# A change to a kernel

A Trainium2 kernel in raw Bass. Each change is traced through the code before it is run; then its result is given, and at the end why.

## The inputs

The reference program's inputs, by name, type and shape:

~~~text
L0_attn_hidden_states: float32 [4, 1024, 256]
L0_attn_q_w: float32 [256, 2048]
L0_attn_k_w: float32 [256, 2048]
L0_attn_v_w: float32 [256, 2048]
L0_attn_q_conv_w: float32 [2048, 4]
L0_attn_k_conv_w: float32 [2048, 4]
L0_attn_v_conv_w: float32 [2048, 4]
L0_attn_f_w1: float32 [256, 128]
L0_attn_f_w2: float32 [128, 2048]
L0_attn_b_w: float32 [256, 16]
L0_attn_A_log: float32 [16]
L0_attn_dt_bias: float32 [2048]
L0_attn_g_w1: float32 [256, 128]
L0_attn_g_w2: float32 [128, 2048]
L0_attn_g_b2: float32 [2048]
L0_attn_o_norm_w: float32 [128]
L0_attn_o_w: float32 [2048, 256]
L0_ffn_Wr: float32 [16, 256]
L0_ffn_bias: float32 [16]
L0_ffn_Wg: float32 [16, 256, 128]
L0_ffn_Wu: float32 [16, 256, 128]
L0_ffn_Wd: float32 [16, 128, 256]
L0_ffn_sWg: float32 [256, 128]
L0_ffn_sWu: float32 [256, 128]
L0_ffn_sWd: float32 [128, 256]
~~~

## The kernel

This version passes the check below. Parts that the changes do not touch are left out, as marked.

~~~python
from contextlib import ExitStack
import numpy as np
import concourse.bass as bass
from concourse import mybir
FP = mybir.dt.float32
U32 = mybir.dt.uint32
ALU = mybir.AluOpType
ACT = mybir.ActivationFunctionType
B, T, D = 4, 1024, 256
H, DK = 16, 128
P = 128
KT = D // P
NCH = T // P
TAPS = 4
HALO = TAPS - 1
W = P + HALO
LEVELS = 7
HALF = P // 2
PRIMED = 1
E = 16
I = 128
EPS_NORM, EPS_L2, EPS_TOPK, EPS_LN = 1e-5, 1e-6, 1e-9, 1e-5
def build(nc, a, out):
    ctx = ExitStack()
    with ctx:
        def sb(name, shape, dt=FP):
            return ctx.enter_context(nc.sbuf_tensor(name, shape, dt))
        def ps(name):
            return ctx.enter_context(nc.psum_tensor(name, [P, 512], FP))
        def sem(name):
            return ctx.enter_context(nc.semaphore(name))
        def sems(name, n):
            return [sem(f"{name}{k}") for k in range(n)]
        XT = KT * (NCH + 1) * B * W
        XF = NCH * B * P
        arena = sb("arena", [P, XT + 2 * XF])
        xT = arena[:, 0:XT].rearrange("p (k c b w) -> p k c b w", k=KT, c=NCH + 1, b=B)
# ... lines 38 to 42 left out
        ow = sb("ow", [P, H, D])
        wqkv = sb("wqkv", [P, 3, KT, DK])
# ... lines 45 to 52 left out
        ident = sb("ident", [P, P])
        ones = sb("ones", [P, 1])
# ... lines 55 to 57 left out
        qkd = sb("qkd", [P, 4, B, P])
        pre = sb("pre", [P, 2, B, P])
        sq = sb("sq", [P, 2, B, P])
        fsp = sb("fsp", [P, 4, B, P])
        FQ = sb("FQ", [P, 2, B, P])
        KR = sb("KR", [P, B, P])
        PB = sb("PB", [P, B * (P - 1)])
        NT = sb("NT", [P, LEVELS, B, P])
        XL = sb("XL", [P, LEVELS, B, P])
        TM = sb("TM", [P, B, P])
        TT = sb("TT", [P, B, P])
        AT = sb("AT", [P, B, P])
        R = sb("R", [P, B, P])
        U = sb("U", [P, B, P])
        KRt = sb("KRt", [P, B, P])
        S = sb("S", [P, B, P])
        gt = sb("gt", [P, B, P])
        G = sb("G", [P, B, P])
# ... lines 76 to 81 stand in the diff
        flatN = NT[:].rearrange("p l b n -> p (l b n)")
        flatZ = XL[:].rearrange("p l b n -> p (l b n)")
        xn = flatN[:, 0:1024].rearrange("p (b n) -> p b n", b=B)
# ... lines 85 to 88 left out
        hw = [qkd[:, s] for s in range(2)]
        hT = [qkd[:, 2 + s] for s in range(2)]
# ... lines 91 to 100 left out
        top, topi, topf = (AT[:, 2, 8 * B * x:8 * B * (x + 1)].rearrange("p (b n) -> p b n", b=B) for x in range(3))
# ... lines 102 to 105 left out
        wsel = AT[:, 1, 0:2 * B * E].rearrange("p (x b e) -> p x b e", x=2, b=B)
        wexp = sb("wexp", [P, E + 1, B])
        pj = ctx.enter_context(nc.psum_tensor("pj", [P, 2, 2, 512], FP))
        b4, b5, b6, b7 = ps("b4"), ps("b5"), ps("b6"), ps("b7")
        pair = [pj[:, n].rearrange("p a (x w) -> p (a x) w", x=2) for n in range(2)]
        xnat = pre[:].rearrange("p a b n -> p (a b n)").rearrange("p (b n) -> p b n", b=B)
# ... lines 112 to 118 stand in the diff
            v = ap.rearrange("p b (m two n) -> p b m two n", two=2, n=n)
            return v[:, :, :, 0, :], v[:, :, :, 1, :]
        def part(bank, lo, n):
            return bank[:, lo:lo + B * HALF].rearrange("p (b m n) -> p b m n", b=B, n=n)
        s_const = sem("s_const")
        s_chain = {k: sem(f"s_chain_{k}") for k in ("pool", "dve", "act")}
        s_ld = sem("s_ld")
        s_xin, s_xtr, s_xcp, s_xtc, s_xfm, s_xfc = (sem(n) for n in ("s_xin", "s_xtr", "s_xcp", "s_xtc", "s_xfm", "s_xfc"))
        s_bm, s_bc, s_apm = sem("s_bm"), sem("s_bc"), sem("s_apm")
        w_loaded = sems("w_loaded", 5)
        proj_done = sems("proj_done", 5)
        tap_done = sems("tap_done", 3)
        conv_step = sems("conv_step", 3)
# ... lines 132 to 143 stand in the diff
        lvl_upd = sem("lvl_upd")
# ... lines 145 to 151 stand in the diff
            sem(n) for n in ("g_done", "o2_done", "osum_mm", "ms_done", "ms_eps", "ms_pow", "r_ready", "out_mm", "acc_done"))
        m_w = sem("m_w")
        (m_x, m_y, m_st, m_ag, m_ep, m_rs, m_x1, m_tr, m_xT, m_lg, m_lb, m_mx, m_nm, m_ex, m_de, m_rc, m_pr, m_tp, m_ti, m_tf,
         m_ts, m_te, m_tr2, m_tw, m_s0, m_s1, m_we, m_seed, m_fin, m_s2, m_st2, m_ag2, m_ep2, m_rs2, m_yo, m_out) = (
            sem(n) for n in ("m_x m_y m_st m_ag m_ep m_rs m_x1 m_tr m_xT m_lg m_lb m_mx m_nm m_ex m_de m_rc m_pr m_tp m_ti m_tf "
                             "m_ts m_te m_tr2 m_tw m_s0 m_s1 m_we m_seed m_fin m_s2 m_st2 m_ag2 m_ep2 m_rs2 m_yo m_out").split())
        gu_mm, silu_e, h_e, ht_mm, ht_e, dn_mm = (sem(n) for n in ("gu_mm", "silu_e", "h_e", "ht_mm", "ht_e", "dn_mm"))
        def wait(eng, s, value):
# ... lines 160 to 167 stand in the diff
                with eng.Fori(0, NCH - 1) as c:
                    body(h * NCH + c, h, c, h, c + 1)
                body(h * NCH + (NCH - 1), h, NCH - 1, h + 1, 0)
        def bcast(ap, shape):
            return ap.to_broadcast(shape)
        block = ctx.enter_context(nc.Block())
# ... lines 174 to 180 stand in the diff
            for dst, src in (
                (convw[:, 0, 0:H], a["q_conv_w"].rearrange("(h p) t -> p h t", p=P)),
                (convw[:, 1, 0:H], a["k_conv_w"].rearrange("(h p) t -> p h t", p=P)),
# ... lines 184 to 188 left out
                (ow[:], a["o_w"].rearrange("(h p) n -> p h n", p=P)),
                (wrn, a["Wr"]),
                (R[:, 0:2], a["f_w1"].rearrange("(k p) n -> p k n", p=P)),
# ... lines 192 to 194 left out
            ):
                sp.dma_start(dst, src, allow_slow_non_contiguous=True).then_inc(s_ld, 16)
                n += 1
            def weights(h, prev):
                for x, name in enumerate(("q_w", "k_w", "v_w")):
                    wait(sp, proj_done[x], prev)
                    sp.dma_start(wqkv[:, x], a[name].rearrange("(k p) (h n) -> p k h n", p=P, n=DK)[:, :, h, :]
                                 ).then_inc(w_loaded[x], 16)
                for x, (dst, name) in enumerate(((wf2, "f_w2"), (wg2, "g_w2"))):
                    wait(sp, proj_done[3 + x], prev)
                    sp.dma_start(dst[:], a[name].rearrange("p (h n) -> p h n", n=DK)[:, h, :]).then_inc(w_loaded[3 + x], 16)
# ... lines 206 to 226 left out
            def store(g):
                sp.wait_ge(m_yo, (g + 1) * B)
                sp.dma_start(odst[:, g], yo).then_inc(m_out, 16)
# ... lines 230 to 234 left out
            sp.wait_ge(m_out, PRIMED + 16 * NCH)
        @block.gpsimd
        def _(pool):
# ... lines 238 to 250 left out
            link(nc.gpsimd.affine_select(out=ident[:], in_=ident[:], compare_op=ALU.not_equal, fill=1.0, base=0,
                                         pattern=[[-1, P]], channel_multiplier=1))
            for l in range(LEVELS):
                n = 1 << l
                m = HALF // n
                v = mask[:, l].rearrange("p (m n) -> p m n", n=n)
                link(nc.gpsimd.affine_select(out=v, in_=v, compare_op=ALU.is_ge, fill=0.0, base=0,
                                             pattern=[[-2 * n, m], [0, n]], channel_multiplier=1))
# ... lines 259 to 273 stand in the diff
                                        ).then_inc(inv_done, 1)
                pool.wait_ge(inv_done, j + 1)
                wait(pool, cur_done, j)
                nc.gpsimd.tensor_tensor(nxt[:, 0], sinv[:, 1], beta[:, h, c, :], ALU.mult).then_inc(nxt1, 1)
                nc.gpsimd.tensor_tensor(nxt[:, 3], sinv[:, 0], sinv[:, 0], ALU.mult)
                nc.gpsimd.tensor_copy(nxt[:, 2], sinv[:, 0])
                pool.wait_ge(nxt1, j + 1)
                nc.gpsimd.tensor_tensor(nxt[:, 1], nxt[:, 0], sinv[:, 1], ALU.mult).then_inc(nxt_done, 1)
            def stage_a_keep(j, h, c):
# ... lines 283 to 293 stand in the diff
            def blocks(l):
                if l == 0:
# ... lines 296 to 307 stand in the diff
                    if l:
                        pool.wait_ge(blk_done, upto(l - 1, i))
                    nc.gpsimd.tensor_tensor(blocks(l + 1), pl[:, :, 0], pl[:, :, 1], ALU.mult).then_inc(blk_done, 1)
                    pool.wait_ge(lvl_mm, upto(l, i))
                    if l == 0:
                        pool.wait_ge(init_done, i + 1)
                    else:
                        pool.wait_ge(lvl_upd, upto(l - 1, i))
                    kl, _ = halves(KR[:], n)
                    kl = kl.rearrange("p b m n -> p (b m) n")
                    nc.gpsimd.tensor_tensor(kl, kl, bcast(pl[:, :, 1:2], [P, B * HALF // n, n]), ALU.mult)
# ... lines 319 to 329 stand in the diff
                nc.gpsimd.tensor_tensor(rr[:, 2], rr[:, 1], cur[:, 2], ALU.mult).then_inc(r_ready, 1)
            over_quads(pool, prologue, body)
# ... lines 332 to 337 left out
        def _(act):
# ... lines 339 to 342 left out
            nc.scalar.activation(negA[:, 0:H], b4[:, 0:H], ACT.Exp).then_inc(s_chain["act"], 1)
            act.wait_ge(s_chain["act"], 1)
            nc.scalar.mul(negA[:, 0:H], negA[:, 0:H], -1.0).then_inc(s_chain["act"], 1)
            nc.scalar.copy(wrT[:], b4[:, 64:64 + KT * E].rearrange("p (k e) -> p k e", k=KT)).then_inc(s_chain["act"], 1)
            nc.scalar.mul(ow[:], ow[:], onw[:]).then_inc(s_chain["act"], 1)
            act.wait_ge(s_chain["act"], 4)
            with act.Fori(0, NCH) as c:
                act.wait_ge(s_xtr, c + 1)
                act.wait_ge(s_bm, PRIMED + c)
                nc.scalar.copy(xs, pj[:, 0].rearrange("p a n -> p (a n)")).then_inc(s_xcp, 1)
                act.wait_ge(s_xfm, c + 1)
                nc.scalar.copy(xf[:, c], b5[:])
                nc.scalar.copy(xg[:, c], b6[:]).then_inc(s_xfc, 1)
                act.wait_ge(s_bm, PRIMED + c + 1)
                nc.scalar.activation(beta[:, 0:H, c, :].rearrange("p h b -> p b h"),
                                     b7[:, 0:B * H].rearrange("p (b h) -> p b h", b=B), ACT.Sigmoid).then_inc(s_bc, 1)
            def tap(x, j, h):
                act.wait_ge(proj_done[x], j + 1)
                if x == 2:
                    act.wait_ge(silu_done[0], j + 1)
                elif x == 0:
                    wait(act, silu_done[2], j)
                else:
                    wait(act, silu_done[1], j)
                nc.scalar.activation(pre[:, x % 2], pair[x % 2][:, :, 0:P], ACT.Copy, scale=convw[:, x, h, 0:1]
                                     ).then_inc(tap_done[x], 1)
            def silu(x, j):
# ... lines 370 to 375 stand in the diff
                wait(act, sums_done, j)
                if x == 0:
                    wait(act, osum_mm, PRIMED + j - 1)
                nc.scalar.activation(sq[:, x], qkd[:, x], ACT.Square).then_inc(sq_done[x], 1)
            def f_start(j, h):
                act.wait_ge(proj_done[3], j + 1)
                wait(act, f_sum, j)
                f = quad(bank_f)
                nc.scalar.activation(fsp[:, 1], f, ACT.Abs, bias=dtb[:, bass.ds(h, 1)]).then_inc(f_abs, 1)
                nc.scalar.activation(fsp[:, 0], f, ACT.Relu, bias=dtb[:, bass.ds(h, 1)]).then_inc(f_relu, 1)
            def f_e(j):
                act.wait_ge(f_abs, j + 1)
# ... lines 388 to 393 stand in the diff
                wait(act, lvl_upd, upto(0, j - 1))
                wait(act, blk_done, upto(0, j - 1))
                nc.scalar.activation(qkd[:, 3], fsp[:, 3], ACT.Exp, scale=negA[:, bass.ds(h, 1)]).then_inc(d_exp, 1)
            def gate(j, h):
                act.wait_ge(proj_done[4], j + 1)
                wait(act, g_done, j)
                nc.scalar.activation(gt[:], quad(bank_g), ACT.Tanh, bias=gb2h[:, bass.ds(h, 1)], scale=0.5).then_inc(gate_done, 1)
            def prologue(j, h, c):
# ... lines 402 to 407 left out
                silu(0, j)
                square(0, j)
                tap(2, j, h)
                silu(1, j)
                square(1, j)
                silu(2, j)
# ... lines 414 to 445 stand in the diff
            over_quads(act, prologue, body)
            with act.Fori(0, NCH) as g:
                act.wait_ge(m_tr, g + 1)
                nc.scalar.copy(x1T, pj[:, 0].rearrange("p a n -> p (a n)").rearrange("p (k n) -> p k n", k=KT)).then_inc(m_xT, 1)
# ... lines 450 to 457 left out
                with act.Fori(0, E // 2) as e2:
                    for s in range(2):
# ... lines 460 to 464 left out
                        nc.scalar.copy(hT[s], quad(b4)).then_inc(ht_e, 1)
                act.wait_ge(ht_mm, PRIMED + n0 + E + 1)
                nc.scalar.copy(hT[0], quad(b4)).then_inc(ht_e, 1)
        @block.vector
        def _(dve):
            with dve.Fori(0, NCH) as c:
                dve.wait_ge(s_xcp, PRIMED + c + 1)
# ... lines 472 to 476 left out
            def conv(x, j, h, taps=range(1, TAPS)):
                src = pair[x % 2]
                for t in taps:
                    if t == 1:
                        dve.wait_ge(tap_done[x], j + 1)
                    else:
                        dve.wait_ge(conv_step[x], 2 * j + t - 1)
                    nc.vector.scalar_tensor_tensor(
                        pre[:, x % 2], src[:, :, t:t + P], convw[:, x, h, t:t + 1], pre[:, x % 2], ALU.mult, ALU.add
                    ).then_inc(conv_done[x] if t == HALO else conv_step[x], 1)
            def f_low(j):
# ... lines 488 to 496 stand in the diff
                f_low(j)
                conv(0, j, h)
# ... lines 499 to 504 stand in the diff
                    n = 1 << l
                    pp = quad(b4).rearrange("p b (x m n) -> p b x m n", x=2, n=n)
                    mk = bcast(mask[:, l].rearrange("p (m n) -> p m n", n=n).unsqueeze(1), [P, B, HALF // n, n])
                    dve.wait_ge(lvl_mm, upto(l, i))
                    if l == 0:
                        dve.wait_ge(at_init, i + 1)
                    else:
                        dve.wait_ge(qk_done, upto(l - 1, i))
                    _, right = halves(NT[:, l], n)
                    nc.vector.tensor_tensor(right, pp[:, :, 0], mk, ALU.mult).then_inc(kk_done, 1)
                    _, right = halves(AT[:], n)
                    nc.vector.copy_predicated(right, mk.bitcast(U32), pp[:, :, 1]).then_inc(qk_done, 1)
                def x_scale(l):
# ... lines 518 to 596 stand in the diff
                dve.wait_ge(s_mm, i + 1)
                dve.wait_ge(lvl_upd, upto(6, i))
# ... lines 599 to 614 stand in the diff
                    if b % 2:
                        ins.then_inc(acc_done, 1)
# ... lines 617 to 620 left out
            def normed(src, dst, st, ag, ep, rs, done, g):
                for b in range(B):
                    nc.vector.bn_stats(stats[:, b], src[:, b]).then_inc(st, 1)
# ... lines 624 to 628 left out
                nc.vector.tensor_scalar(rstd[:], mv[:, :, 1], EPS_LN, None, ALU.add).then_inc(ep, 1)
# ... lines 630 to 633 left out
            with dve.Fori(0, NCH) as g:
                dve.wait_ge(m_x, 16 * (g + 1))
                dve.wait_ge(m_seed, PRIMED + g)
                dve.wait_ge(acc_done, PRIMED + 2 * H * NCH)
                nc.vector.tensor_tensor(x1[:], xn[:], acc[:, g], ALU.add).then_inc(m_y, 1)
# ... lines 639 to 641 left out
                nc.vector.tensor_tensor(logit, b4[:, 0:B * E].rearrange("p (b e) -> p b e", b=B),
                                        bcast(rbias[:].unsqueeze(1), [P, B, E]), ALU.add).then_inc(m_lb, 1)
# ... lines 644 to 646 left out
                nc.vector.tensor_scalar(nmax[:], nmax[:], -1.0, None, ALU.mult).then_inc(m_nm, 1)
# ... lines 648 to 650 left out
                nc.vector.tensor_tensor(logit, logit, bcast(den[:, 1].unsqueeze(2), [P, B, E]), ALU.mult).then_inc(m_pr, 1)
# ... lines 652 to 661 left out
                nc.vector.tensor_tensor(tsum[:], top[:, :, 0], top[:, :, 1], ALU.add).then_inc(m_ts, 1)
                dve.wait_ge(m_ts, g + 1)
                nc.vector.tensor_scalar(tsum[:], tsum[:], EPS_TOPK, None, ALU.add).then_inc(m_te, 1)
# ... lines 665 to 667 left out
                nc.vector.tensor_tensor(tw[:], top[:, :, 0:2], bcast(tsum[:].unsqueeze(2), [P, B, 2]), ALU.mult).then_inc(m_tw, 1)
                dve.wait_ge(m_tw, g + 1)
                dve.wait_ge(m_tf, g + 1)
                for x, s in ((0, m_s0), (1, m_s1)):
                    for b in range(B):
                        nc.vector.tensor_scalar(wsel[:, x, b], iot[:], topf[:, b, x:x + 1], tw[:, b, x:x + 1],
                                                ALU.is_equal, ALU.mult).then_inc(s, 1)
                dve.wait_ge(m_s0, B * (g + 1))
                dve.wait_ge(m_s1, B * (g + 1))
                nc.vector.tensor_tensor(wexp[:, 0:E].rearrange("p e b -> p b e"), wsel[:, 0], wsel[:, 1], ALU.add).then_inc(m_we, 1)
# ... lines 678 to 696 left out
                dve.wait_ge(m_out, PRIMED + 16 * g)
                for half in range(2):
                    ins = nc.vector.tensor_copy(yo[:, 2 * half:2 * half + 2].rearrange("p b n -> p (b n)"), (b5, b6)[half][:])
                ins.then_inc(m_s2, 1)
                dve.wait_ge(m_s2, PRIMED + g + 1)
                normed(yo, yo, m_st2, m_ag2, m_ep2, m_rs2, m_yo, g)
        @block.tensor
        def _(pe):
            def mm(o, l, r, start=True, stop=True, **kw):
                return nc.tensor.matmul(o, l, r, start=start, stop=stop, **kw)
# ... lines 707 to 713 left out
            with pe.Fori(0, NCH) as c:
                pe.wait_ge(s_xin, 16 * (c + 1))
                pe.wait_ge(s_xcp, PRIMED + c)
# ... lines 717 to 720 left out
                pe.wait_ge(s_xcp, PRIMED + c + 1)
                pe.wait_ge(s_xfc, PRIMED + c)
                for bank, w in ((b5, 0), (b6, 2)):
                    for k in range(KT):
                        ins = mm(bank[:], R[:, w + k], xs[:, k * 512:(k + 1) * 512], start=(k == 0), stop=(k == KT - 1))
                ins.then_inc(s_xfm, 1)
                pe.wait_ge(s_bc, PRIMED + c)
                pe.wait_ge(s_xtc, c + 1)
                for b in range(B):
                    for k in range(KT):
                        ins = mm(b7[:, b * H:(b + 1) * H], xs[:, k * 512 + b * P:k * 512 + (b + 1) * P], bw[:, k],
                                 start=(k == 0), stop=(k == KT - 1))
# ... lines 733 to 769 stand in the diff
                proj(1, j, h, c)
# ... lines 771 to 776 stand in the diff
                    n = 1 << l
# ... lines 778 to 784 stand in the diff
                    right = FQ[:].rearrange("p x b (m two n) -> p x b m two n", two=2, n=n)[:, :, :, :, 1, :]
                    for b in range(B):
                        ins = mm(quad(b4)[:, b], KR[:, b], right[:, :, b])
                    ins.then_inc(lvl_mm, 1)
                def x_(l):
# ... lines 790 to 800 stand in the diff
                    ins.then_inc(x_mm, 1)
# ... lines 802 to 821 stand in the diff
                        pe.wait_ge(x_done, upto(l, i))
                        _, right = halves(TT[:], 1 << l)
# ... lines 824 to 848 stand in the diff
                t_(2)
# ... lines 850 to 858 stand in the diff
                t_(4)
                proj(2, j, hn, cn, (0,))
                tt_(4)
                x_(5)
# ... lines 863 to 903 stand in the diff
            with pe.Fori(0, NCH) as g:
                pe.wait_ge(m_x1, B * (g + 1))
                for k in range(KT):
                    for b in range(B):
                        ins = nc.tensor.transpose(pj[:, 0, k, b * P:(b + 1) * P], x1[:, b, k * P:(k + 1) * P], ident[:])
                ins.then_inc(m_tr, 1)
                pe.wait_ge(m_s2, PRIMED + g)
                for half in range(2):
                    ins = mm((b5, b6)[half][:], ident[:], x1[:, 2 * half:2 * half + 2].rearrange("p b n -> p (b n)"),
                             start=True, stop=False, skip_group_check=True)
                ins.then_inc(m_seed, 1)
# ... lines 915 to 970 left out
~~~

## The check

Each version is built for the chip and then run in the instruction-level simulator with its race detector on. The run must end, and the outputs must be finite and agree with the reference within bounds. A version can fail by a data race, a semaphore race, a deadlock, NaN or inf, wrong values, a read of memory that it has not written, or a refusal by the build. The simulator fills memory that was never written with NaN and refuses most reads of bytes that still belong to an earlier tile. The race detector takes semaphore waits and drains, with what follows from them, as order. Queue order serves between TensorE's matmuls and transposes, except in the row-tile case below; on another engine it does not order a compute instruction's write after an earlier compute instruction's read, whatever the distance. It also counts as data races, when nothing orders them, two engines on one PSUM bank and 32-partition quadrant, reads included; two matmuls from different row tiles of one tiling mode into one bank and quadrant; and two Pool instructions in which different Q7 cores both read or both write the same 16 partitions, the cores being counted from each operand's start partition. A wait on an engine's compute instruction covers its earlier compute instructions. Most reads of SBUF or PSUM bytes last written under another tensor's name are refused, padding included.

## Change 1, to the kernel above

~~~diff
--- before.py
+++ after.py
@@ -76,6 +76,7 @@
         onesrow, alog = KRt[0:1, 0], KRt[0:1, 1, 0:H]
         nxt = sb("nxt", [P, 4, B])
         cur = sb("cur", [P, 4, B])
+        qk = sb("qk", [P, B])
         ssum = sb("ssum", [P, 2, B])
         sinv = sb("sinv", [P, 2, B])
         rr = sb("rr", [P, 3, B])
@@ -112,7 +113,8 @@
         xs = fsp[:, 0:2].rearrange("p a b n -> p (a b n)")
         gu = pair
         bank_f, bank_g = pj[:, 1, 0], pj[:, 1, 1]
-        sums_qk = pj[:, 0, 0, 0:2 * B].rearrange("p (x b) -> p x b", x=2)
+        sums_qk = bank_f[:, 0:3 * B].rearrange("p (x b) -> p x b", x=3)
+        sums_o = bank_f[:, 3 * B:4 * B]
         def quad(bank):
             return bank[:, 0:512].rearrange("p (b n) -> p b n", b=B)
         def halves(ap, n):
@@ -132,12 +134,14 @@
         conv_done = sems("conv_done", 3)
         silu_done = sems("silu_done", 3)
         sq_done = sems("sq_done", 2)
+        qk_prod = sem("qk_prod")
         sums_done, sums_read, inv_done, nxt1, nxt_done, cur_done = (
             sem(n) for n in ("sums_done", "sums_read", "inv_done", "nxt1", "nxt_done", "cur_done"))
+        cur_beta = sem("cur_beta")
         f_abs, f_relu, f_exp, f_ln, f_w1, f_sub, f_add, f_sum, d_exp, d_done, gate_done = (
             sem(n) for n in ("f_abs", "f_relu", "f_exp", "f_ln", "f_w1", "f_sub", "f_add", "f_sum", "d_exp", "d_done", "gate_done"))
-        init_done, tt_init, diag_done, vt_done, at_init, vp_done = (
-            sem(n) for n in ("init_done", "tt_init", "diag_done", "vt_done", "at_init", "vp_done"))
+        init_done, tm_init, tt_init, vt_done, at_init, vp_done = (
+            sem(n) for n in ("init_done", "tm_init", "tt_init", "vt_done", "at_init", "vp_done"))
         x_mm, x_done, t_mm, t_add, kr_init = (sem(n) for n in ("x_mm", "x_done", "t_mm", "t_add", "kr_init"))
         lvl_mm = sem("lvl_mm")
         blk_done = sem("blk_done")
@@ -145,7 +149,7 @@
         kk_done = sem("kk_done")
         qk_done = sem("qk_done")
         tt_mm = sem("tt_mm")
-        tt_ready = sem("tt_ready")
+        tt_copied = sem("tt_copied")
         krt_mm, krt_done, y_mm, r_done, u_mm, u_done, o_mm, s_mm, s_done = (
             sem(n) for n in ("krt_mm", "krt_done", "y_mm", "r_done", "u_mm", "u_done", "o_mm", "s_mm", "s_done"))
         g_done, o2_done, osum_mm, ms_done, ms_eps, ms_pow, r_ready, out_mm, acc_done = (
@@ -160,8 +164,8 @@
             if isinstance(value, int) and value <= 0:
                 return
             eng.wait_ge(s, value)
-        def upto(l, i, first=0, last=LEVELS - 1):
-            return i * (last - first + 1) + (l - first + 1)
+        def upto(l, i, levels=LEVELS):
+            return i * levels + (l + 1)
         def over_quads(eng, stage_a, body):
             stage_a(0, 0, 0)
             with eng.Fori(0, H) as h:
@@ -174,7 +178,7 @@
         names = ("q", "k", "v")
         @block.sync
         def _(sp):
-            for s in (o_mm, r_ready, acc_done, s_done, o2_done, osum_mm, s_bm, s_xcp, s_xfc, s_bc, m_seed, m_s2, m_out,
+            for s in (o_mm, r_ready, acc_done, s_done, o2_done, osum_mm, ms_done, s_bm, s_xcp, s_xfc, s_bc, m_seed, m_s2, m_out,
                       h_e, ht_e, ht_mm):
                 sp.sem_inc(s, PRIMED)
             n = 0
@@ -259,15 +263,17 @@
                 link(nc.gpsimd.affine_select(out=v, in_=v, compare_op=ALU.is_ge, fill=0.0, base=n - 1,
                                              pattern=[[2 * n, m], [0, n]], channel_multiplier=-1))
             nc.gpsimd.memset(acc[:], 0.0).then_inc(s_const, 1)
-            def stage_a(j, h, c):
-                pool.wait_ge(f_w1, j + 1)
-                nc.gpsimd.tensor_tensor(fsp[:, 3], fsp[:, 1], fsp[:, 3], ALU.subtract).then_inc(f_sub, 1)
+            def softplus_add(j):
                 pool.wait_ge(f_relu, j + 1)
                 pool.wait_ge(f_sub, j + 1)
                 nc.gpsimd.tensor_tensor(fsp[:, 3], fsp[:, 3], fsp[:, 0], ALU.add).then_inc(f_add, 1)
+            def softplus_sum(j):
                 pool.wait_ge(f_add, j + 1)
                 pool.wait_ge(f_ln, j + 1)
                 nc.gpsimd.tensor_tensor(fsp[:, 3], fsp[:, 3], fsp[:, 2], ALU.add).then_inc(f_sum, 1)
+            def stage_a_prod(j):
+                pool.wait_ge(silu_done[1], j + 1)
+                nc.gpsimd.tensor_tensor(fsp[:, 2], qkd[:, 0], qkd[:, 1], ALU.mult).then_inc(qk_prod, 1)
             def stage_a_cols(j, h, c):
                 pool.wait_ge(sums_read, j + 1)
                 nc.gpsimd.tensor_tensor(sinv[:], ssum[:], mhalf[:, 0:2 * B].rearrange("p (x b) -> p x b", x=2), ALU.pow
@@ -283,11 +289,20 @@
                 pool.wait_ge(d_exp, j + 1)
                 nc.gpsimd.tensor_tensor(qkd[:, 3, :, 0], qkd[:, 3, :, 0], bcast(keep[:, bass.ds(c, 1)], [P, B]), ALU.mult
                                         ).then_inc(d_done, 1)
+            def init(j):
+                pool.wait_ge(silu_done[1], j + 1)
+                pool.wait_ge(d_done, j + 1)
+                pool.wait_ge(o_mm, PRIMED + j)
+                nc.gpsimd.tensor_tensor(FQ[:, 0], qkd[:, 1], qkd[:, 3], ALU.mult)
+                nc.gpsimd.tensor_tensor(FQ[:, 1], qkd[:, 0], qkd[:, 3], ALU.mult).then_inc(init_done, 1)
             def prologue(j, h, c):
                 pool.wait_ge(s_bc, PRIMED + NCH)
-                stage_a(j, h, c)
+                softplus_add(j)
+                softplus_sum(j)
                 stage_a_keep(j, h, c)
+                stage_a_prod(j)
                 stage_a_cols(j, h, c)
+                init(j)
             off = [0]
             for l in range(LEVELS):
                 off.append(off[-1] + B * (HALF >> l))
@@ -296,12 +311,6 @@
                     return qkd[:, 3].rearrange("p b n -> p (b n)")
                 return PB[:, off[l - 1]:off[l]]
             def body(i, h, c, hn, cn):
-                pool.wait_ge(silu_done[1], i + 1)
-                pool.wait_ge(o_mm, PRIMED + i)
-                pool.wait_ge(d_done, i + 1)
-                nc.gpsimd.tensor_tensor(FQ[:, 0], qkd[:, 1], qkd[:, 3], ALU.mult)
-                pool.wait_ge(silu_done[0], i + 1)
-                nc.gpsimd.tensor_tensor(FQ[:, 1], qkd[:, 0], qkd[:, 3], ALU.mult).then_inc(init_done, 1)
                 for l in range(LEVELS):
                     n = 1 << l
                     pl = blocks(l).rearrange("p (m two) -> p m two", two=2)
@@ -319,11 +328,15 @@
                     fr = FQ[:].rearrange("p x b (m two n) -> p x (b m) two n", two=2, n=n)[:, :, :, 1, :]
                     nc.gpsimd.tensor_tensor(fr, fr, bcast(pl[:, :, 0:1].unsqueeze(1), [P, 2, B * HALF // n, n]), ALU.mult
                                             ).then_inc(lvl_upd, 1)
-                    if l == 1:
-                        stage_a(i + 1, hn, cn)
+                    if l == 2:
+                        softplus_add(i + 1)
                     if l == 3:
+                        softplus_sum(i + 1)
+                    if l == 5:
                         stage_a_keep(i + 1, hn, cn)
+                stage_a_prod(i + 1)
                 stage_a_cols(i + 1, hn, cn)
+                init(i + 1)
                 pool.wait_ge(ms_eps, i + 1)
                 nc.gpsimd.tensor_tensor(rr[:, 1], rr[:, 0], mhalf[:, 0:B], ALU.pow).then_inc(ms_pow, 1)
                 pool.wait_ge(ms_pow, i + 1)
@@ -370,6 +383,7 @@
                 act.wait_ge(conv_done[x], j + 1)
                 wait(act, init_done, j)
                 wait(act, vt_done, j)
+                wait(act, qk_prod, j)
                 nc.scalar.activation(qkd[:, x], pre[:, x % 2], ACT.Silu).then_inc(silu_done[x], 1)
             def square(x, j):
                 act.wait_ge(silu_done[x], j + 1)
@@ -388,6 +402,7 @@
                 nc.scalar.activation(fsp[:, 1], fsp[:, 1], ACT.Exp, scale=-1.0).then_inc(f_exp, 1)
             def f_l(j):
                 act.wait_ge(f_exp, j + 1)
+                wait(act, sums_done, j)
                 nc.scalar.activation(fsp[:, 2], fsp[:, 1], ACT.Ln, bias=1.0).then_inc(f_ln, 1)
             def f_d(j, h):
                 act.wait_ge(f_sum, j + 1)
@@ -414,32 +429,23 @@
                 gate(j, h)
             def body(i, h, c, hn, cn):
                 j = i + 1
-                def tt(l):
-                    act.wait_ge(tt_mm, upto(l, i))
-                    nc.scalar.copy(TT[:], quad(b7)).then_inc(tt_ready, 1)
                 f_start(j, hn)
-                tt(0)
                 f_e(j)
-                tt(1)
                 f_l(j)
                 tap(0, j, hn)
-                tt(2)
                 f_d(j, hn)
-                tt(3)
                 tap(1, j, hn)
                 silu(0, j)
-                tt(4)
                 square(0, j)
-                tt(5)
                 silu(1, j)
                 square(1, j)
                 tap(2, j, hn)
                 act.wait_ge(krt_mm, i + 1)
                 nc.scalar.copy(KRt[:], quad(b4)).then_inc(krt_done, 1)
-                silu(2, j)
                 act.wait_ge(u_mm, i + 1)
                 nc.scalar.copy(U[:], quad(b5)).then_inc(u_done, 1)
-                act.wait_ge(g_done, i + 1)
+                silu(2, j)
+                act.wait_ge(o_mm, PRIMED + i + 1)
                 act.wait_ge(sums_done, j + 1)
                 nc.scalar.activation(sq[:, 0], quad(b6), ACT.Square).then_inc(o2_done, 1)
                 gate(j, hn)
@@ -488,9 +494,12 @@
                 dve.wait_ge(f_exp, j + 1)
                 wait(dve, d_exp, j)
                 nc.vector.tensor_scalar(fsp[:, 3], fsp[:, 1], 1.0, 1.0, ALU.add, ALU.subtract).then_inc(f_w1, 1)
+                dve.wait_ge(f_w1, j + 1)
+                nc.vector.tensor_tensor(fsp[:, 3], fsp[:, 1], fsp[:, 3], ALU.subtract).then_inc(f_sub, 1)
             def sums(j):
                 dve.wait_ge(sums_done, j + 1)
                 wait(dve, nxt_done, j)
+                nc.vector.tensor_copy(qk[:], sums_qk[:, 2])
                 nc.vector.tensor_scalar(ssum[:, 1], sums_qk[:, 1], EPS_L2, None, ALU.add)
                 nc.vector.tensor_scalar(ssum[:, 0], sums_qk[:, 0], EPS_L2, float(DK), ALU.add, ALU.mult).then_inc(sums_read, 1)
             def prologue(j, h, c):
@@ -499,6 +508,29 @@
                 conv(1, j, h)
                 conv(2, j, h)
                 sums(j)
+                init_k(j)
+                init_t(j)
+                init_cols(j)
+                init_rest(j)
+            def init_k(j):
+                dve.wait_ge(silu_done[1], j + 1)
+                wait(dve, krt_mm, j)
+                nc.vector.tensor_copy(KR[:], qkd[:, 1]).then_inc(kr_init, 1)
+                nc.vector.tensor_copy(TM[:], bcast(ident[:].unsqueeze(1), [P, B, P])).then_inc(tm_init, 1)
+            def init_t(j):
+                wait(dve, u_mm, j)
+                nc.vector.tensor_copy(TT[:], bcast(ident[:].unsqueeze(1), [P, B, P])).then_inc(tt_init, 1)
+            def init_cols(j):
+                dve.wait_ge(nxt_done, j + 1)
+                nc.vector.tensor_copy(cur[:, 0], nxt[:, 0])
+                nc.vector.tensor_scalar(cur[:, 1], nxt[:, 1], -1.0, None, ALU.mult).then_inc(cur_beta, 1)
+            def init_rest(j):
+                dve.wait_ge(vt_done, j + 1)
+                dve.wait_ge(cur_beta, j + 1)
+                nc.vector.tensor_tensor(R[:], quad(b7), bcast(cur[:, 0].unsqueeze(2), [P, B, P]), ALU.mult).then_inc(vp_done, 1)
+                dve.wait_ge(sums_read, j + 1)
+                nc.vector.tensor_tensor(AT[:], bcast(ident[:].unsqueeze(1), [P, B, P]), bcast(qk[:].unsqueeze(2), [P, B, P]),
+                                        ALU.mult).then_inc(at_init, 1)
             def body(i, h, c, hn, cn):
                 j = i + 1
                 def level(l):
@@ -518,79 +550,81 @@
                     n = 1 << l
                     dve.wait_ge(x_mm, upto(l, i))
                     left, _ = halves(XL[:, l], n)
-                    src = halves(quad(b5), n)[0] if l == 0 else part(b5, 0, n)
-                    nc.vector.tensor_tensor(left, src,
+                    x = halves(quad(b5), n)[0] if l == 0 else part(b5, 0, n)
+                    nc.vector.tensor_tensor(left, x,
                                             bcast(cur[:, 1].unsqueeze(2).unsqueeze(3), [P, B, HALF // n, n]),
                                             ALU.mult).then_inc(x_done, 1)
                 def add_t(l):
                     n = 1 << l
                     left, _ = halves(TM[:], n)
                     if l == 0:
+                        dve.wait_ge(tm_init, i + 1)
                         dve.wait_ge(x_done, upto(0, i))
-                        dve.wait_ge(tt_init, i + 1)
                         new, _ = halves(XL[:, 0], n)
                     else:
-                        dve.wait_ge(t_mm, upto(l, i, 1, LEVELS - 2))
-                        dve.wait_ge(t_add, upto(l - 1, i, 0, LEVELS - 2))
+                        dve.wait_ge(t_mm, i * (LEVELS - 2) + l)
+                        dve.wait_ge(t_add, upto(l - 1, i, LEVELS - 1))
                         new = part(b6, 0, n)
                     nc.vector.tensor_tensor(left, left, new, ALU.add).then_inc(t_add, 1)
-                def add_tt():
-                    dve.wait_ge(tt_mm, upto(6, i))
-                    dve.wait_ge(tt_ready, upto(5, i))
-                    _, right = halves(TT[:], HALF)
-                    nc.vector.tensor_tensor(right, right, part(b7, 0, HALF), ALU.add).then_inc(tt_ready, 1)
-                dve.wait_ge(o_mm, PRIMED + i)
-                dve.wait_ge(silu_done[1], i + 1)
-                nc.vector.tensor_copy(KR[:], qkd[:, 1]).then_inc(kr_init, 1)
-                nc.vector.tensor_copy(TM[:], bcast(ident[:].unsqueeze(1), [P, B, P])).then_inc(tt_init, 1)
+                def copy_tt(l):
+                    n = 1 << l
+                    dve.wait_ge(tt_mm, upto(l, i))
+                    if l == 0:
+                        dve.wait_ge(tt_init, i + 1)
+                    else:
+                        dve.wait_ge(tt_copied, upto(l - 1, i))
+                    _, right = halves(TT[:], n)
+                    if l < LEVELS - 1:
+                        _, new = halves(quad(b7), n)
+                        nc.vector.tensor_copy(right, new).then_inc(tt_copied, 1)
+                    else:
+                        nc.vector.tensor_tensor(right, right, part(b7, 0, n), ALU.add).then_inc(tt_copied, 1)
                 dve.wait_ge(nxt_done, i + 1)
                 dve.wait_ge(r_ready, PRIMED + i)
-                nc.vector.tensor_copy(cur[:, 0], nxt[:, 0])
-                nc.vector.tensor_scalar(cur[:, 1], nxt[:, 1], -1.0, None, ALU.mult)
                 nc.vector.tensor_scalar(cur[:, 2], nxt[:, 2], 0.5, None, ALU.mult)
                 nc.vector.tensor_scalar(cur[:, 3], nxt[:, 3], 1.0 / DK, None, ALU.mult).then_inc(cur_done, 1)
-                dve.wait_ge(diag_done, i + 1)
-                nc.vector.tensor_tensor(AT[:], quad(b7), bcast(ident[:].unsqueeze(1), [P, B, P]), ALU.mult).then_inc(at_init, 1)
-                dve.wait_ge(vt_done, i + 1)
-                dve.wait_ge(cur_done, i + 1)
-                nc.vector.tensor_tensor(R[:], quad(b5), bcast(cur[:, 0].unsqueeze(2), [P, B, P]), ALU.mult).then_inc(vp_done, 1)
                 level(0)
-                level(1)
                 x_scale(0)
                 add_t(0)
+                level(1)
+                copy_tt(0)
+                x_scale(1)
+                level(2)
+                add_t(1)
                 f_low(j)
-                x_scale(1)
-                add_t(1)
-                level(2)
-                conv(0, j, hn, (1,))
+                copy_tt(1)
                 x_scale(2)
                 level(3)
                 add_t(2)
-                conv(0, j, hn, (2,))
+                conv(0, j, hn, (1, 2))
+                copy_tt(2)
                 x_scale(3)
+                level(4)
+                add_t(3)
                 conv(0, j, hn, (3,))
-                add_t(3)
-                level(4)
-                conv(1, j, hn, (1,))
+                copy_tt(3)
                 x_scale(4)
                 level(5)
                 add_t(4)
-                conv(1, j, hn, (2,))
+                conv(1, j, hn, (1, 2))
+                copy_tt(4)
                 x_scale(5)
                 level(6)
                 add_t(5)
                 conv(1, j, hn, (3,))
+                copy_tt(5)
                 x_scale(6)
-                conv(2, j, hn, (1,))
-                add_tt()
-                conv(2, j, hn, (2,))
                 dve.wait_ge(y_mm, i + 1)
                 dve.wait_ge(vp_done, i + 1)
                 for b in range(B):
                     ins = nc.vector.scalar_tensor_tensor(R[:, b], quad(b4)[:, b], cur[:, 1, b:b + 1], R[:, b], ALU.mult, ALU.add)
                 ins.then_inc(r_done, 1)
-                conv(2, j, hn, (3,))
+                copy_tt(6)
+                conv(2, j, hn)
                 sums(j)
+                init_k(j)
+                init_t(j)
+                init_cols(j)
                 dve.wait_ge(o_mm, PRIMED + i + 1)
                 dve.wait_ge(gate_done, i + 1)
                 nc.vector.scalar_tensor_tensor(G[:], gt[:], 1.0, quad(b6), ALU.add, ALU.mult).then_inc(g_done, 1)
@@ -599,16 +633,18 @@
                 dve.wait_ge(blk_done, upto(6, i))
                 p128 = PB[:, B * (P - 2):B * (P - 1)]
                 for b in range(B):
-                    ins = nc.vector.scalar_tensor_tensor(S[:, b], S[:, b], p128[:, b:b + 1], quad(b7)[:, b], ALU.mult, ALU.add)
+                    ins = nc.vector.scalar_tensor_tensor(S[:, b], S[:, b], p128[:, b:b + 1], quad(b4)[:, b], ALU.mult, ALU.add)
                 ins.then_inc(s_done, 1)
                 dve.wait_ge(osum_mm, PRIMED + i + 1)
-                nc.vector.tensor_tensor(rr[:, 0], b5[:, 0:B], cur[:, 3], ALU.mult).then_inc(ms_done, 1)
-                dve.wait_ge(ms_done, i + 1)
+                dve.wait_ge(cur_done, i + 1)
+                nc.vector.tensor_tensor(rr[:, 0], sums_o, cur[:, 3], ALU.mult).then_inc(ms_done, 1)
+                dve.wait_ge(ms_done, PRIMED + i + 1)
                 nc.vector.tensor_scalar(rr[:, 0], rr[:, 0], EPS_NORM, None, ALU.add).then_inc(ms_eps, 1)
+                init_rest(j)
                 dve.wait_ge(out_mm, i + 1)
                 dve.wait_ge(r_ready, PRIMED + i + 1)
                 for b in range(B):
-                    bank = (b4, b6)[b // 2]
+                    bank = (b5, b6)[b // 2]
                     o = acc[:, c, b, :]
                     ins = nc.vector.scalar_tensor_tensor(o, bank[:, (b % 2) * D:(b % 2 + 1) * D], rr[:, 2, b:b + 1], o,
                                                          ALU.mult, ALU.add)
@@ -733,37 +769,42 @@
                 ins.then_inc(s_bm, 1)
             pe.wait_ge(s_bc, PRIMED + NCH)
             pe.wait_ge(s_chain["act"], 4)
-            def proj(x, j, h, c, part_of=(0, 1)):
-                pe.wait_ge(w_loaded[x], 16 * h + 16)
-                if 0 not in part_of:
-                    pass
-                elif x == 0:
-                    wait(pe, sums_read, j)
-                elif x == 1:
-                    pe.wait_ge(f_relu, j + 1)
-                elif x == 2:
-                    pe.wait_ge(conv_done[0], j + 1)
-                for half in part_of:
+            def proj(x, j, h, c, pairs=(0, 1)):
+                if 0 in pairs:
+                    pe.wait_ge(w_loaded[x], 16 * h + 16)
+                    if x == 0:
+                        wait(pe, conv_done[2], j)
+                    elif x == 1:
+                        pe.wait_ge(f_relu, j + 1)
+                        wait(pe, gate_done, j)
+                    elif x == 2:
+                        pe.wait_ge(conv_done[0], j + 1)
+                for two in pairs:
                     for k in range(KT):
-                        ins = mm(pair[x % 2][:, 2 * half:2 * half + 2, 0:W], wqkv[:, x, k], xT[:, k, c, 2 * half:2 * half + 2, :],
+                        ins = mm(pair[x % 2][:, 2 * two:2 * two + 2, 0:W], wqkv[:, x, k], xT[:, k, c, 2 * two:2 * two + 2, :],
                                  start=(k == 0), stop=(k == KT - 1))
-                if 1 in part_of:
+                if 1 in pairs:
                     ins.then_inc(proj_done[x], 1)
             def proj_f(j, h, c):
                 pe.wait_ge(w_loaded[3], 16 * h + 16)
-                wait(pe, gate_done, j)
+                wait(pe, ms_done, PRIMED + j - 1)
                 mm(bank_f, wf2[:], xf[:, c]).then_inc(proj_done[3], 1)
             def proj_g(j, h, c):
                 pe.wait_ge(w_loaded[4], 16 * h + 16)
                 pe.wait_ge(conv_done[1], j + 1)
                 mm(bank_g, wg2[:], xg[:, c]).then_inc(proj_done[4], 1)
             def sums(j):
-                pe.wait_ge(conv_done[2], j + 1)
-                for x in range(2):
-                    pe.wait_ge(sq_done[x], j + 1)
+                pe.wait_ge(conv_done[1], j + 1)
+                for x, s in enumerate((sq_done[0], sq_done[1], qk_prod)):
+                    pe.wait_ge(s, j + 1)
                     for b in range(B):
-                        ins = mm(sums_qk[:, x, b:b + 1], sq[:, x, b], ones[:])
+                        ins = mm(sums_qk[:, x, b:b + 1], (sq[:, 0, b], sq[:, 1, b], fsp[:, 2, b])[x], ones[:])
                 ins.then_inc(sums_done, 1)
+            def v_turned(j):
+                pe.wait_ge(silu_done[2], j + 1)
+                for b in range(B):
+                    ins = nc.tensor.transpose(quad(b7)[:, b], qkd[:, 2, b], ident[:])
+                ins.then_inc(vt_done, 1)
             def prologue(j, h, c):
                 proj_f(j, h, c)
                 proj(0, j, h, c)
@@ -771,6 +812,7 @@
                 proj(2, j, h, c)
                 proj_g(j, h, c)
                 sums(j)
+                v_turned(j)
             def body(i, h, c, hn, cn):
                 j = i + 1
                 def level(l):
@@ -778,7 +820,7 @@
                     if l == 0:
                         pe.wait_ge(init_done, i + 1)
                         pe.wait_ge(kr_init, i + 1)
-                        pe.wait_ge(acc_done, PRIMED + 2 * i)
+                        pe.wait_ge(s_done, PRIMED + i)
                     else:
                         pe.wait_ge(lvl_upd, upto(l - 1, i))
                         pe.wait_ge(qk_done, upto(l - 1, i))
@@ -790,11 +832,11 @@
                     n = 1 << l
                     pe.wait_ge(kk_done, upto(l, i))
                     if l == 0:
-                        pe.wait_ge(vp_done, i + 1)
+                        pe.wait_ge(acc_done, PRIMED + 2 * i)
                         for b in range(B):
                             ins = nc.tensor.transpose(quad(b5)[:, b], NT[:, 0, b], ident[:])
                     else:
-                        pe.wait_ge(t_add, upto(l - 1, i, 0, LEVELS - 2))
+                        pe.wait_ge(t_add, upto(l - 1, i, LEVELS - 1))
                         left, _ = halves(TM[:], n)
                         for b in range(B):
                             ins = mm(part(b5, 0, n)[:, b], NT[:, l, b], left[:, b])
@@ -802,20 +844,18 @@
                 def t_(l):
                     n = 1 << l
                     pe.wait_ge(x_done, upto(l, i))
-                    if l == 1:
-                        pe.wait_ge(acc_done, PRIMED + 2 * i)
-                    pe.wait_ge(tt_ready, upto(l - 1, i))
+                    pe.wait_ge(tt_copied, upto(l - 1, i))
                     left, _ = halves(XL[:, l], n)
                     for b in range(B):
                         ins = mm(part(b6, 0, n)[:, b], TT[:, b], left[:, b])
                     ins.then_inc(t_mm, 1)
                 def tt_(l):
                     if l == 0:
-                        pe.wait_ge(at_init, i + 1)
+                        pe.wait_ge(vp_done, i + 1)
                     else:
-                        pe.wait_ge(tt_ready, upto(l - 1, i))
+                        pe.wait_ge(tt_copied, upto(l - 1, i))
                     if l < LEVELS - 1:
-                        pe.wait_ge(t_add, upto(l, i, 0, LEVELS - 2))
+                        pe.wait_ge(t_add, upto(l, i, LEVELS - 1))
                         for b in range(B):
                             ins = nc.tensor.transpose(quad(b7)[:, b], TM[:, b], ident[:])
                     else:
@@ -824,25 +864,16 @@
                         for b in range(B):
                             ins = mm(part(b7, 0, 1 << l)[:, b], XL[:, l, b], right[:, b])
                     ins.then_inc(tt_mm, 1)
-                pe.wait_ge(s_done, PRIMED + i)
-                pe.wait_ge(silu_done[2], i + 1)
-                for b in range(B):
-                    ins = mm(quad(b7)[:, b], qkd[:, 1, b], qkd[:, 0, b])
-                ins.then_inc(diag_done, 1)
-                pe.wait_ge(r_ready, PRIMED + i)
-                for b in range(B):
-                    ins = nc.tensor.transpose(quad(b5)[:, b], qkd[:, 2, b], ident[:])
-                ins.then_inc(vt_done, 1)
                 level(0)
                 proj_f(j, hn, cn)
+                proj(0, j, hn, cn, (0,))
+                x_(0)
                 level(1)
-                x_(0)
-                proj(0, j, hn, cn, (0,))
                 tt_(0)
                 x_(1)
+                level(2)
+                t_(1)
                 proj(0, j, hn, cn, (1,))
-                t_(1)
-                level(2)
                 tt_(1)
                 x_(2)
                 level(3)
@@ -850,9 +881,9 @@
                 proj(1, j, hn, cn, (0,))
                 tt_(2)
                 x_(3)
+                level(4)
+                t_(3)
                 proj(1, j, hn, cn, (1,))
-                t_(3)
-                level(4)
                 tt_(3)
                 x_(4)
                 level(5)
@@ -863,41 +894,42 @@
                 level(6)
                 t_(5)
                 proj(2, j, hn, cn, (1,))
+                pe.wait_ge(lvl_upd, upto(6, i))
+                pe.wait_ge(qk_done, upto(6, i))
+                for b in range(B):
+                    ins = nc.tensor.transpose(quad(b4)[:, b], KR[:, b], ident[:])
+                ins.then_inc(krt_mm, 1)
                 tt_(5)
                 x_(6)
-                pe.wait_ge(lvl_upd, upto(6, i))
-                pe.wait_ge(qk_done, upto(6, i))
-                for b in range(B):
-                    ins = nc.tensor.transpose(quad(b4)[:, b], KR[:, b], ident[:])
-                ins.then_inc(krt_mm, 1)
-                tt_(6)
+                proj_g(j, hn, cn)
                 pe.wait_ge(krt_done, i + 1)
                 for b in range(B):
                     ins = mm(quad(b4)[:, b], FQ[:, 0, b], S[:, b])
                 ins.then_inc(y_mm, 1)
+                tt_(6)
                 sums(j)
-                pe.wait_ge(tt_ready, upto(6, i))
+                pe.wait_ge(tt_copied, upto(6, i))
                 pe.wait_ge(r_done, i + 1)
                 for b in range(B):
                     ins = mm(quad(b5)[:, b], TT[:, b], R[:, b])
                 ins.then_inc(u_mm, 1)
                 for b in range(B):
                     mm(quad(b6)[:, b], S[:, b], FQ[:, 1, b], start=(b == 0), stop=False, skip_group_check=True)
-                proj_g(j, hn, cn)
                 pe.wait_ge(u_done, i + 1)
                 for b in range(B):
                     ins = mm(quad(b6)[:, b], U[:, b], AT[:, b], start=False, stop=(b == B - 1), skip_group_check=True)
                 ins.then_inc(o_mm, 1)
                 for b in range(B):
-                    ins = mm(quad(b7)[:, b], KRt[:, b], U[:, b])
+                    ins = mm(quad(b4)[:, b], KRt[:, b], U[:, b])
                 ins.then_inc(s_mm, 1)
+                v_turned(j)
                 pe.wait_ge(o2_done, PRIMED + i + 1)
                 for b in range(B):
-                    ins = mm(b5[:, b:b + 1], sq[:, 0, b], ones[:])
+                    ins = mm(sums_o[:, b:b + 1], sq[:, 0, b], ones[:])
                 ins.then_inc(osum_mm, 1)
                 pe.wait_ge(g_done, i + 1)
                 for b in range(B):
-                    ins = mm((b4, b6)[b // 2][:, (b % 2) * D:(b % 2 + 1) * D], G[:, b], ow[:, h, :])
+                    ins = mm((b5, b6)[b // 2][:, (b % 2) * D:(b % 2 + 1) * D], G[:, b], ow[:, h, :])
                 ins.then_inc(out_mm, 1)
             over_quads(pe, prologue, body)
             pe.wait_ge(m_w, 16 * 10)
~~~

### Trace

1. The hunks, in order.
- New SBUF `qk` [P, B].
- `sums_qk` moves from `pj[:,0,0]` to `bank_f` columns 0..11; new `sums_o` is `bank_f` columns 12..15.
- Semaphores: `qk_prod`, `cur_beta` added; `diag_done` gives way to `tm_init`; `tt_ready` becomes `tt_copied`.
- `upto` takes a level count. `ms_done` is primed.
- Pool: `stage_a` is split, the subtract leaves; `stage_a_prod` writes `fsp[:,2]`; the `FQ` writes move to `init(j)`.
- ScalarE: `silu` waits `qk_prod`; `f_l` waits `sums_done`; `tt` copies removed; `silu(2)` moves after the `U` copy; the `b6` Square waits `o_mm` in place of `g_done`.
- VectorE: `f_low` gains the subtract; `sums` copies `qk`; new `init_k`, `init_t`, `init_cols`, `init_rest`, `copy_tt`; `S` reads `b4`; `rr` reads `sums_o`; `acc` reads `b5`, `b6`.
- TensorE: `proj` waits change; `proj_f` waits `ms_done`; `sums` has three groups; `v_turned` writes `b7`; `krt`, `proj_g`, `tt_(6)` move; `s_mm` goes to `b4`, `osum` to `sums_o`, `out_mm` to `b5`, `b6`.

2. Build. `qk` adds 16 bytes per partition, and PSUM stays at eight banks. The new Pool operands (`qkd`, `fsp`, `FQ`) are SBUF over 128 partitions. Each new VectorE instruction has at most one PSUM input. Both SBUF inputs of the `AT` multiply start at partition 0. These operands are legal.

3. Counts. The old `upto(l,i,1,5)` is 5i+l, which equals `i*(LEVELS-2)+l`; `t_` runs for l=1..5. `upto(l,i,6)` is 6i+l+1, matching six `add_t` calls. `tt_copied` rises 7 per trip. `ms_done` is 1+i on entry to trip i. `proj_f(j)` waits 1+i, that is 1, 64 and 128 at i=0, 63 and 127, each met on entry. VectorE waits 2+i after its own increment.

4. Prologue progress. TensorE `sums(0)` needs `qk_prod` 1. Pool gives it after `softplus_add` (`f_sub` from `f_low`), `softplus_sum`, `stage_a_keep` and `silu_done[1]`. `init_cols` needs `nxt_done` 1, which follows `sums_read`. `init_rest` needs `vt_done` 1, which follows `silu_done[2]`. Lines 402 to 407 of the ScalarE prologue are left out. The printed waits form no cycle.

5. Body progress, i=0.
- `f_d(1)` needs `f_sum` 2, given after Pool level 3. VectorE `f_low` sits after `add_t(1)` and needs only `f_exp` 2 and `d_exp` 1.
- `krt_done` needs ScalarE past `tap(2)`. `proj_done[2]` comes before the `krt` transposes, and `conv(1,(3,))` before `copy_tt(5)`.
- `u_mm` needs `r_done` and `copy_tt(6)`, both ahead of `conv(2)` and `init_t`.
- `v_turned(1)` needs `silu(2)`, which follows the `U` copy and `conv(2)`.
- Once ScalarE is past `silu(2, j)`, `o2_done` needs only `o_mm` and `sums_done`.

Every wait has a producer that can run, on this trip and later ones.

6. Is `fsp[:,2]` overwritten under a reader? Pool reads it in `softplus_sum` and writes it in `stage_a_prod`. Between them `stage_a_keep` waits `d_exp`, and `f_d` began with `act.wait_ge(f_sum, j + 1)`, which orders the pair. The next Ln write waits `sums_done` j, after TensorE's read. `wait(act, qk_prod, j)` protects `qkd[:,0:2]`.

7. `cur`, `TM`, `TT`, `KR`, `AT`.
- `init_cols(j)` writes `cur[:,1]` after the `r_done` reads; `wait(dve, u_mm, j)` in `init_t` orders them, since TensorE waited `r_done` before `u_mm`.
- `TM` is read by `tt_(5)` and `x_(6)` after `krt_mm`, but `copy_tt(6)` has waited `tt_mm` upto(6) before `init_k`.
- `KR` is covered by `krt_mm`, which follows `lvl_upd` upto(6).
- `AT` is rewritten after VectorE's `o_mm` wait, and `qk` is read after `sums_read`.
- `copy_tt(l)` writes `TT` after `tt_mm` for level l, issued after `t_(l)`.

8. Banks `b4`, `b5`, `b7`.
- `b4`: `y` waits `krt_done`; `s_mm` follows the `r_done` wait; `level(0)` waits `s_done`.
- `b5`: `u_mm` follows `tt_copied` upto(6), which covers `x_scale(6)`; `out_mm` follows `u_done`; `x_(0)` waits `acc_done`.
- `b7`: `v_turned` follows `tt_copied` upto(6); `tt_(0)` waits `vp_done`.

All three banks change hands through a semaphore.

9. Bank `b6` after `o_mm`, trip i=0. ScalarE runs `act.wait_ge(o_mm, PRIMED + i + 1)`, `act.wait_ge(sums_done, j + 1)`, then `activation(sq[:, 0], quad(b6), ACT.Square)`. VectorE runs `wait_ge(o_mm, 2)`, `wait_ge(gate_done, 1)`, then `scalar_tensor_tensor(G[:], gt[:], 1.0, quad(b6), ...)`.

Is the Square after the `G` read? The latest VectorE event known to ScalarE is `conv_done[2]` 2, through `silu(2, j)`, and it comes before `G`. The waits on `u_mm` and `o_mm` carry only `r_done` and `tt_copied`. The wait on `g_done` inside `gate(j, hn)` comes after the Square.

Is `G` after the Square? `gate_done` 1 came from the prologue. `nxt_done` 2 comes from Pool, whose waits reach ScalarE only as far as `square(1, j)`, through `sums_done`. VectorE learns of `o2_done` first through `osum_mm`, after `G`.

The removed `act.wait_ge(g_done, i + 1)` was the edge between the two. The Trainium skill, PSUM — Partial Sum Buffer, states that a ScalarE read and a VectorE read on one bank and quadrant at once collide. The check counts this as a data race, reads included. Both instructions read all 512 columns on 128 partitions with no order, on every trip.

10. `bank_f`. `proj_f(1)` follows `kr_init` 1, which comes after VectorE `sums(0)`. TensorE `sums(j)` waits `conv_done[1]`, and `proj(1)` waits `f_relu`; those accesses are ordered.

Is the `osum` write `mm(sums_o[:, b:b + 1], ...)` ordered after VectorE's `sums(j)` reads of columns 0..11? TensorE has waited `silu_done[2]` 2, which implies `conv_done[2]` 2, the instruction just before `sums(j)`. It has also waited `o2_done` 2, which by step 9 no longer implies `g_done`. TensorE's own `g_done` wait comes after `osum_mm`. No wait reaches `sums_read` 2, so a TensorE write and VectorE reads share the bank unordered. Disjoint columns do not separate them under the check's bank rule.

11. `bank_g`. `gate(j)` reads it after `proj_done[4]`, and the next writer `proj(1)` has `wait(pe, gate_done, j)`. `proj_f` does not touch this bank, so its lost `gate_done` wait leaves no gap.

12. Weighing. The printed code shows no refusal, deadlock or count mismatch, and the prologue and levels of trip 0 are ordered. The first fault is the unordered ScalarE and VectorE reads of `b6` near the end of trip 0, missing an edge on every schedule. The `sums_o` write against the `sums_qk` reads in `bank_f` is a second conflict of the same kind in that trip. The run is expected to stop on a PSUM bank data race.

Verdict before the run: it fails with a data race (chance of passing: 4 in 100).

### Result

The version failed with a data race.

~~~text
PsumBankConflict: PSUM bank conflict (core 0): DVE READ(b6) and the earlier Activation READ(b6) both use PSUM bank 6, partitions 0-31, and nothing orders them: the earlier instruction is Activation instruction #67 and engine DVE is only synchronized with Activation instructions through #65.
Prior Instruction I-678 : ACT Activation wait:S[sums_done]>=R[Activation_tmp_598] out=[dt.float32@sq_set:[[1024, 128], [1, 512]]] in=[dt.float32@b6_set:[[512, 128], [1, 512]], 0, 1, 0] func=ActivationFunctionType.Square  update:S[o2_done]++1
Current Instruction I-1167 : DVE TensorScalarPtr wait:S[gate_done]>=R[DVE_tmp_931] out=[dt.float32@G_set:[[512, 128], [1, 512]]] in=[dt.float32@gt_set:[[512, 128], [1, 512]], 1, dt.float32@b6_set:[[512, 128], [1, 512]]] op0=AluOpType.add reverse0=False op1=AluOpType.mult reverse1=False apply_transpose=False is_tensor_scalar_addr=False is_scalar_tensor_tensor=True is_tensor_tensor_scan=False negate_second_output=False  update:S[g_done]++1
~~~

## Trying a fix

Step 9 found this fault. Activation #67, I-678, is the Square of `quad(b6)`; I-1167 is the DVE `G` read, synchronized only through Activation #65. The missing order is `g_done` before the Square, which also supplies the `bank_f` order missing in step 10.

~~~diff
--- before.py
+++ after.py
@@ -446,5 +446,5 @@
                 nc.scalar.copy(U[:], quad(b5)).then_inc(u_done, 1)
                 silu(2, j)
-                act.wait_ge(o_mm, PRIMED + i + 1)
+                act.wait_ge(g_done, i + 1)
                 act.wait_ge(sums_done, j + 1)
                 nc.scalar.activation(sq[:, 0], quad(b6), ACT.Square).then_inc(o2_done, 1)
~~~

`g_done` at i+1 puts the Square after the `G` read and, through it, after `o_mm`. `o2_done` then carries VectorE's earlier `sums(j)` reads to TensorE before `sums_o` is written. `G` needs the previous `gate_done`, not this trip's Square, so no cycle appears and the count is met once per trip. The remaining risk is a later fault that the early stop hid, above all after the last trip, where lines are left out. Chance of passing: 84 in 100.

The patched version passed the check.

The run confirms that the restored `act.wait_ge(g_done, i + 1)` clears the reported pair and that no other fault shows; the patched version was not run on a chip. The patch cures the `b6` race. By the code, it also orders the `sums_o` matmuls after VectorE's `sums(j)` reads, an edge that no run tested alone. It gives up only the Square's release at `o_mm`; the rest of the change stands.

## Why change 1 failed

The deciding rule is in the check and in the Trainium skill, PSUM — Partial Sum Buffer: two engines on one bank and quadrant collide, reads included. Before the change, ScalarE's `g_done` wait held the Square behind the `G` read of `b6`.

A chip would be harmed when the reads overlap: that page reports status 1004 and mostly wrong read data (not run on a chip).

The trace in hindsight. Step 9 decided it. One statement there is false: that Pool's waits before `nxt_done` 2 reach ScalarE "only as far as `square(1, j)`". Pool waits `sums_read` 2, which VectorE gives after its `y_mm` 1 wait, and TensorE waited `krt_done` 1 before `y_mm`, so they reach the later `KRt` copy. VectorE's own `o_mm` 2 wait reaches the `U` copy, through `u_done`. Both copies and `silu(2, j)` precede the Square, so the finding stands.

Step 10's `bank_f` conflict was not reported, as the first run stopped earlier. In step 3, "each met on entry" is too strong for 64 and 128: TensorE can enter trip 63 or 127 before VectorE gives the previous trip's `ms_done`. The wait then holds TensorE until that increment, which needs nothing from the new trip, so the count still fits. Step 4 rested on left-out prologue lines; the first run got past them into `body`, and the patched version ran to the end.

To carry over. When a change swaps one engine's wait before a PSUM read for the producer's semaphore, list every other engine that reads that bank in the same quadrants and find the wait that orders the readers among themselves. When a small result moves into spare columns of a shared bank, check its matmul against every other engine's access to that bank in the same quadrants, since disjoint columns still collide there.
